# A change to a kernel

A Trainium2 kernel in raw Bass. Each change is traced through the code before it is run; then its result is given, and at the end why.

## The inputs

The reference program's inputs, by name, type and shape:

~~~text
x: float32 [16, 256, 256]
ctx_1024: float32 [16, 256, 256]
L0_attn_w_attn: float32 [768, 256]
L0_attn_w_proj: float32 [256, 256]
L0_xattn_W_diff: float32 [256, 256]
L0_xattn_b_diff: float32 [256]
L0_xattn_ln_g: float32 [256]
L0_xattn_ln_b: float32 [256]
L0_xattn_W1: float32 [1024, 256]
L0_xattn_b1: float32 [1024]
L0_xattn_W2: float32 [256, 1024]
L0_xattn_b2: float32 [256]
L0_ffn_w_router: float32 [256]
L0_ffn_W_qkv: float32 [768, 256]
L0_ffn_W_out: float32 [256, 256]
L0_ffn_g1: float32 [256]
L0_ffn_g2: float32 [256]
L0_ffn_W1: float32 [682, 256]
L0_ffn_W2: float32 [682, 256]
L0_ffn_W3: float32 [256, 682]
~~~

## The kernel

This version passes the check below. Parts that the changes do not touch are left out, as marked.

~~~python
from contextlib import ExitStack
import numpy as np
import concourse.bass as bass
from concourse import mybir
F32 = mybir.dt.float32
F32R = mybir.dt.float32r
BF16 = mybir.dt.bfloat16
ALU = mybir.AluOpType
ACT = mybir.ActivationFunctionType
AX = mybir.AxisListType
B, T, D = 16, 256, 256
P = 128
TT = T // P
DC = D // P
NH, HD = 16, 16
R = 128
MLP = 1024
FF = 682
# ... lines 19 to 26 left out
for _name, _n in (("ident", P), ("tri_ones", P), ("head_block", P),
                  ("tie_mask", TT * T), ("iota", 1), ("iota_row", P), ("even", 1), ("odd", 1),
# ... lines 29 to 34 left out
a_done+ b_up_1+ b_gelu_0+ a_normed b_mean b_glo_2+ a_kept+ c_dput+ c_xo+ b_ghi_0+ b_up_2+ c_h2tp+ b_down_0+
a_proj+ b_gelu_1+ b_glo_3+ b_ghi_1+ c_h2put+ a_yhi+ b_normed c_gate_0+ a_tlo b_gelu_2+ b_o+ b_up_3+ b_down_1+
# ... lines 37 to 39 left out
c_scat+ b_vq c_ylo+ c_normed a_kout a_k c_sbc c_done+ c_rscore a_rstd b_diff a_val b_log c_rank b_dtp a_vput
# ... lines 41 to 43 left out
b_fnormed a_state a_scput_4 c_etp_0 a_score_0 c_w1 c_w7 c_max_3 c_etput_0 b_hlo c_etput_1 c_exp_2 c_score_1
# ... lines 45 to 54 left out
        self.sem, self.per_row = sem, per_row
    def __call__(self, b, k=None):
        return self.sem, b * self.per_row + (self.per_row if k is None else k)
def first(b):
    return isinstance(b, int) and b == 0
# ... lines 60 to 74 left out
def decoder(nc, x, ctx_in, ctx_t, consts, vec_bc, vec_cols, w_a, w_proj, w_diff, w_1, w_2, w_cqk, w_cv, w_out, w_gu, w_3, out):
    ctx = ExitStack()
    with ctx:
# ... lines 78 to 95 left out
        wa = pair("w_attn", [P, DC, 3 * D])
        wp = pair("w_proj", [P, DC, D])
        wd = sb("w_diff", [P, DC, D])
        w1 = pair("w_mlp1", [P, DC, MLP])
        w2 = pair("w_mlp2", [P, MLP // P, D])
        wcv = sb("w_ffn_v", [P, DC, D])
        wo = sb("w_ffn_out", [P, DC, D])
        wgu = pair("w_ffn_gu", [P, DC, 2 * FF])
# ... lines 104 to 107 left out
        a_tr = pair("a_tr", [P, DC, T])
# ... lines 109 to 115 left out
        qT = sb("qT", [P, DC, T])
        qM = sb("qT_by_parity", [P, DC, TT, 2, P])
        kT = sb("kT", [P, DC, T])
# ... lines 119 to 130 left out
        b_s0 = pair("b_s0", [P, 512])
# ... lines 132 to 154 left out
        before = sb("before", [P, 3 * T], BF16)
        sel_t = sb("select_by_rank", [P, T], F32R)
# ... lines 157 to 159 left out
        c_hs = pair("c_hs", [P, DC, R])
# ... lines 161 to 183 left out
        bank = [ctx.enter_context(nc.psum_tensor(f"bank{n}", [P, 512], F32)) for n in range(8)]
        a0, a1, a2, b0, b1, c0, c1, c2 = bank
        A_SCORES = (a0, a1, a2, b1)
        loads = [
            *[(w_a[:, k, :], 3 * D, (wa[0][:, k, :], wa[1][:, k, :])) for k in range(DC)],
            (w_proj, DC * D, tuple(w[:, :, :].rearrange("p k n -> p (k n)") for w in wp)),
            *[(w_1[:, k, :], MLP, (w1[0][:, k, :], w1[1][:, k, :]), ln_g_col[:, k:k + 1]) for k in range(DC)],
            *[(w_2[:, 4 * k:4 * k + 4, :].rearrange("p k n -> p (k n)"), 4 * D,
               tuple(w[:, 4 * k:4 * k + 4, :].rearrange("p k n -> p (k n)") for w in w2)) for k in range(2)],
            *[(w_gu[:, k, h * FF:(h + 1) * FF], FF, tuple(w[:, k, h * FF:(h + 1) * FF] for w in wgu),
# ... lines 194 to 205 left out
        a_tp, a_thi, a_tlo, a_qk, a_qout, a_kout, a_phi, a_mask = (
            sig("a_tp"), sig("a_thi"), sig("a_tlo"), sig("a_qk", 2), sig("a_qout", 2), sig("a_kout", 2),
# ... lines 208 to 211 left out
        a_score, a_scput, a_att, a_y, a_yhi, a_ylo, a_proj, a_done = (
            sig("a_score", TT), sig("a_scput", 8), sig("a_att", TT), sig("a_y"), sig("a_yhi"), sig("a_ylo"),
            sig("a_proj"), sig("a_done"))
# ... lines 215 to 223 left out
        b_fmean, b_frstd, b_fnormed, b_fb2, b_htp, b_hhi, b_hlo = (
            sig("b_fmean", 2 * TT), sig("b_frstd", 2), sig("b_fnormed", TT), sig("b_fb2"), sig("b_htp"),
            sig("b_hhi"), sig("b_hlo"))
        b_up, b_gelu, b_ghi, b_glo, b_down = sig("b_up", 4), sig("b_gelu", 8), sig("b_ghi", 4), sig("b_glo", 4), sig("b_down", 4)
# ... lines 228 to 238 left out
        c_o, c_xo, c_h2put, c_h2rms, c_h2tp, c_h2hi, c_h2lo = (
            sig("c_o"), sig("c_xo"), sig("c_h2put", 2), sig("c_h2rms", 4), sig("c_h2tp"), sig("c_h2hi"), sig("c_h2lo"))
        c_gu, c_tanh, c_gate, c_gtp, c_gthi, c_gtlo, c_ff, c_y, c_yhi, c_ylo, c_scat, c_done = (
            sig("c_gu", 3), sig("c_tanh", 2), sig("c_gate", 4), sig("c_gtp", 2), sig("c_gthi", 2), sig("c_gtlo", 2),
            sig("c_ff"), sig("c_y"), sig("c_yhi"), sig("c_ylo"), sig("c_scat"), sig("c_done"))
# ... lines 244 to 256 left out
        GATE = ((c1, c2, 0, 3 * P), (c0, c1, 3 * P, FF - 3 * P))
        G_BANK = (c2, c0)
# ... lines 259 to 310 left out
        def _(pool):
            nc.gpsimd.memset(ones_bf[:, :], 1.0).then_inc(ones_set.sem, 1)
            pool.wait_ge(const_in.sem, 16)
            add_bc = lambda out_, in_, vec: nc.gpsimd.tensor_tensor(
                out_, in_, vec.unsqueeze(1).broadcast_to([P, TT, D]), ALU.add)
            def power(b, source, in_, eps, out_, done):
                pool.wait_ge(*source(b))
                pool.sem_inc(passed.sem, 1)
                nc.gpsimd.tensor_scalar(out_, in_, eps, None, ALU.add).then_inc(done.sem, 1)
                pool.wait_ge(*done(b, 1))
                nc.gpsimd.tensor_tensor(out_, out_, C["minus_half"][:, 0:out_.shape[1]], ALU.pow).then_inc(done.sem, 1)
            def a_rstd_(b):
                power(b, a_mean, a_mv[:, :, 1], LN_EPS, a_rs[:, :], a_rstd)
            def a_kept_(b):
                if not first(b):
# ... lines 326 to 330 left out
            def low(out_, full, high, done):
                nc.gpsimd.tensor_tensor(out_, full, high.bitcast(F32), ALU.subtract).then_inc(done.sem, 1)
            def a_ylo_(b):
                pool.wait_ge(*a_yhi(b))
                low(flat(a_tr[1][:, :, :]), flat(a_norm[:, :, :]), flat(a_tr[0][:, :, :]), a_ylo)
            def b_rstd_(b):
                power(b, b_mean, b_mv[:, :, 1], LN_EPS, b_rs[:, :], b_rstd)
            def b_kept_(b):
                pool.wait_ge(*a_done(b))
                if not first(b):
# ... lines 341 to 344 left out
            def b_qb_(b):
                pool.wait_ge(*b_normed(b))
                if not first(b):
# ... lines 348 to 356 left out
            def c_rstd_(b):
                if first(b):
# ... lines 359 to 365 left out
            def c_rms1_(b):
# ... lines 367 to 374 left out
                if not first(b):
                    pool.wait_ge(*c_sels(b - 1))
                nc.gpsimd.tensor_tensor(c_r1[:, :], c_ms[:, :], C["minus_half"], ALU.pow).then_inc(c_rms1.sem, 1)
            def c_h2rms_(b):
                pool.wait_ge(*c_h2put(b))
# ... lines 380 to 391 left out
        def _(act_e):
            act_in = nc.scalar.activation
            def copy(out_, in_, done, scale=1.0):
                act_in(out_, in_, ACT.Copy, scale=scale).then_inc(done.sem, 1)
# ... lines 396 to 411 left out
            def a_thi_(b):
                act_e.wait_ge(*a_tp(b))
                if not first(b):
                    act_e.wait_ge(*a_proj(b - 1))
                copy(flat(a_tr[0][:, :, :]), a0[:, :], a_thi)
            def a_qout_(b):
                act_e.wait_ge(*a_qk(b, 1))
                act_in(a_e0[:, :], a1[:, :], ACT.Exp).then_inc(a_qout.sem, 1)
                act_in(flat(qT[:, :, :]), a1[:, :], ACT.Relu).then_inc(a_qout.sem, 1)
            def a_kout_(b):
                act_e.wait_ge(*a_qk(b))
# ... lines 423 to 430 left out
            def a_kput_(b):
                act_e.wait_ge(*a_ktp(b))
                copy(k_tok[:, :], a1[:, 0:D], a_kput)
            def a_mask_(b):
                act_e.wait_ge(*a_phi(b))
                for m, mask in enumerate(("even", "odd")):
# ... lines 437 to 440 left out
            def a_yhi_(b):
                act_e.wait_ge(*a_y(b))
                copy(a_tr[0][:, :, :], a_norm[:, :, :], a_yhi)
            def b_vput_(b):
                act_e.wait_ge(*b_v(b))
                copy(vp[:, :, 0:D], b1[:, :].rearrange("p (t d) -> p t d", t=TT), b_vput)
# ... lines 447 to 449 left out
            def b_tanhk_(b):
                act_e.wait_ge(*ctx_in_s(b))
                if not first(b):
# ... lines 453 to 455 left out
            def b_tanhq_(b):
                act_e.wait_ge(*b_normed(b))
                if not first(b):
# ... lines 459 to 464 left out
            def b_dput_(b):
                act_e.wait_ge(*b_pairtp(b, 1))
                act_e.wait_ge(*b_ratio(b))
                copy(flat(prob[:, TT:2 * TT, :]), b0[:, :], b_pairput)
            def b_rput_(b):
                act_e.wait_ge(*b_pairtp(b))
                copy(flat(prob[:, 0:TT, :]), b1[:, :], b_pairput)
            def b_sexp_(b):
                act_e.wait_ge(*b_sid(b))
                act_in(flat(b_f1[:, :, :]), b0[:, :], ACT.Exp, scale=-1.0 / D ** 0.5).then_inc(b_sexp.sem, 1)
            def b_hhi_(b):
                act_e.wait_ge(*b_htp(b))
                copy(b_s0[0][:, :], b0[:, :], b_hhi)
            def gelu(j):
                def step(b):
                    act_e.wait_ge(*b_up(b, j + 1))
                    if j >= 2:
                        act_e.wait_ge(*b_glo(b, j - 1))
                    for n in range(2):
                        f = 2 * j + n
                        act_in(prob[:, 2 * (j % 2) + n, :], b0[:, n * T:(n + 1) * T], ACT.Gelu,
# ... lines 486 to 497 left out
            def c_qkput_(b):
                act_e.wait_ge(*c_qk(b))
                copy(flat(cq[:, :, :]), c2[:, 0:2 * R], c_qkput)
                for m, mask in enumerate(("even", "odd")):
                    copy(ck[:, :, m, :], c2[:, 2 * R:4 * R].rearrange("p (c r) -> p c r", c=DC), c_qkput, C[mask])
# ... lines 503 to 506 left out
            def c_exp_(g):
                def step(b):
# ... lines 509 to 511 left out
                    if g == 0 and not first(b):
                        act_e.wait_ge(*c_dinv(b - 1))
                    for j, (c, m) in enumerate(((0, 0), (0, 1), (1, 0), (1, 1))):
                        n, head = 4 * g + j, c * NH // DC + 2 * g + m
                        act_in(c_e[g % 2][:, j * R:(j + 1) * R], (c1, c2)[g % 2][:, j * R:(j + 1) * R], ACT.Exp,
# ... lines 517 to 527 left out
            def c_dput_(b):
                act_e.wait_ge(*c_dtp(b))
                copy(c_rden[:, :], c2[:, 0:D], c_dput)
            def c_h2put_(b):
                act_e.wait_ge(*c_xo(b))
                copy(c_h2[:, :], c2[:, 0:D], c_h2put)
                act_in(flat(c_hT[:, :, :]), c2[:, 0:D], ACT.Square, scale=1.0 / D ** 0.5, accum_out=c_sq2[:, :]) \
                    .then_inc(c_h2put.sem, 1)
            def c_h2hi_(b):
                act_e.wait_ge(*c_h2tp(b))
                copy(flat(c_hs[0][:, :, :]), c0[:, 0:D], c_h2hi)
            def c_yhi_(b):
                act_e.wait_ge(*c_y(b))
                copy(flat(c_hs[0][:, :, :]), c_h2[:, :], c_yhi)
            def c_tanh_(j):
                def step(b):
                    gate_bank, _, _, n = GATE[j]
                    act_e.wait_ge(*c_gu(b, j + 1))
# ... lines 546 to 562 left out
        def _(dve):
# ... lines 564 to 574 left out
            def low(out_, full, high, done):
                tt(out_, full, high.bitcast(F32), ALU.subtract).then_inc(done.sem, 1)
# ... lines 577 to 588 left out
            def a_mean_(b):
                dve.wait_ge(*x_in(b))
                if not first(b):
                    dve.wait_ge(*a_normed(b - 1))
                statistics(b, xin, a_st, a_mv, a_mean)
            def a_normed_(b):
                if not first(b):
# ... lines 596 to 598 left out
            def a_tlo_(b):
                dve.wait_ge(*a_thi(b))
                low(flat(a_tr[1][:, :, :]), a0[:, :], flat(a_tr[0][:, :, :]), a_tlo)
            def phi(out_, e, done):
                stt(out_, e, 1.0, out_, ALU.min, ALU.add).then_inc(done.sem, 1)
# ... lines 604 to 613 left out
            def a_csum_(b):
                dve.wait_ge(*a_phi(b))
                for c in range(DC):
                    nc.vector.tensor_tensor_scan(a_e1[:, c * T:(c + 1) * T], kT[:, c, :], kT[:, c, :], 0.0, ALU.add,
# ... lines 618 to 639 left out
            def a_done_(b):
                dve.wait_ge(*a_proj(b))
                dve.wait_ge(*a_kept(b))
                tt(flat(x1[:, :, :]), flat(x1[:, :, :]), a1[:, :], ALU.add).then_inc(a_done.sem, 1)
            def b_mean_(b):
                dve.wait_ge(*a_done(b))
                if first(b):
                    dve.wait_ge(vec_in.sem, 48)
                    dve.wait_ge(b1_fold.sem, DC)
                    tt(b1p[:, :], b0[:, 0:MLP // P], b1_col, ALU.add).then_inc(b1_ready.sem, 1)
                if not first(b):
                    dve.wait_ge(*b_normed(b - 1))
                statistics(b, x1, b_st, b_mv, b_mean)
            def b_normed_(b):
                if not first(b):
# ... lines 655 to 669 left out
            def b_vq_(b):
                dve.wait_ge(*b_vput(b))
                dve.wait_ge(*b_qb(b))
                tt(flat(qb[:, :, :]), b1[:, :], flat(qb[:, :, :]), ALU.add).then_inc(b_vq.sem, 1)
            def b_diff_(b):
                dve.wait_ge(*b_pnorm(b))
                if not first(b):
# ... lines 677 to 682 left out
            def b_fput_(b):
                dve.wait_ge(*b_vq(b))
                for t, bk in enumerate((b1, b0)):
                    dve.wait_ge(*b_fd(b, t + 1))
                    nc.vector.reciprocal(b_z[:, t:t + 1], bk[:, D:D + 1]).then_inc(b_zinv.sem, 1)
                    dve.wait_ge(*b_zinv(b, t + 1))
                    stt(b_f0[:, t, :], bk[:, 0:D], b_z[:, t:t + 1], qb[:, t, :], ALU.mult, ALU.add) \
# ... lines 690 to 695 left out
            def b_hlo_(b):
                dve.wait_ge(*b_hhi(b))
                low(b_s0[1][:, :], b0[:, :], b_s0[0][:, :], b_hlo)
# ... lines 699 to 704 left out
            def b_o_(b):
                dve.wait_ge(*b_down(b))
                dve.wait_ge(*b_fb2(b))
                tt(flat(b_f0[:, :, :]), b1[:, :], flat(qb[:, :, :]), ALU.add).then_inc(b_o.sem, 1)
# ... lines 709 to 723 left out
            def c_mean_(b):
                dve.wait_ge(*b_done(b))
                if first(b):
# ... lines 727 to 731 left out
            def c_normed_(b):
                if not first(b):
# ... lines 734 to 743 left out
            def c_before_(b):
                dve.wait_ge(*c_sbc(b))
                earlier, later = tie_mask[:, 0, :], tie_mask[:, 1, :]
                for out_, s, t, mask, op in ((before[:, 0:T], slice(0, T), 0, earlier, ALU.is_le),
                                             (before[:, 2 * T:3 * T], slice(0, T), 1, later, ALU.is_lt),
                                             (before[:, T:T + P], slice(0, P), 0, later[:, P:T], ALU.is_lt),
                                             (before[:, T + P:2 * T], slice(P, T), 1, earlier[:, 0:P], ALU.is_le)):
                    stt(out_, c0[:, s], c_sc[:, t:t + 1], mask, op, ALU.mult).then_inc(c_before.sem, 1)
            def c_sel_(b):
                dve.wait_ge(*c_rank(b))
                nc.vector.tensor_copy(c_rk[:, :], c1[:, T:T + TT]).then_inc(c_rkput.sem, 1)
# ... lines 755 to 759 left out
            def c_selu_(b):
                dve.wait_ge(*c_rkput(b))
                if not first(b):
                    dve.wait_ge(*c_scat(b - 1))
                ts(sel_t[:, :], c1[:, 0:T], C["iota"], None, ALU.is_equal).then_inc(c_selu.sem, 1)
                for t in range(TT):
                    ts(sel[:, t, :], C["iota_row"], c_rk[:, t:t + 1], None, ALU.is_equal).then_inc(c_selu.sem, 1)
                ts(c_ns[:, :], c_rk[:, :], R - 0.5, None, ALU.is_gt).then_inc(c_nsel.sem, 1)
            def c_ob_(b):
                dve.wait_ge(*c_nsel(b))
                if not first(b):
                    dve.wait_ge(*out_done(b - 1))
                for t in range(TT):
                    stt(ob[:, t, :], c_norm[:, t, :], c_ns[:, t:t + 1], x2[:, t, :], ALU.mult, ALU.add) \
                        .then_inc(c_ob.sem, 1)
            def c_max_(g):
                def step(b):
                    dve.wait_ge(*c_score(b, g // 2 + 1))
                    nc.vector.tensor_reduce(c_nmax[:, 4 * g:4 * g + 4], heads((c1, c2)[g % 2][:, :]), axis=AX.X,
                                            op=ALU.max, negate=True).then_inc(c_max.sem, 1)
                return step
            def c_dinv_(b):
                dve.wait_ge(*c_exp(b))
                nc.vector.reciprocal(c_rd[:, :], c_den[:, :]).then_inc(c_dinv.sem, 1)
            def c_o_(b):
                dve.wait_ge(*c_att(b))
                dve.wait_ge(*c_dput(b))
                tt(flat(c_hT[:, :, :]), c1[:, 0:D], c_rden[:, :], ALU.mult).then_inc(c_o.sem, 1)
            def c_h2lo_(b):
                dve.wait_ge(*c_h2hi(b))
                low(flat(c_hs[1][:, :, :]), c0[:, 0:D], flat(c_hs[0][:, :, :]), c_h2lo)
            def c_gate_(j):
                def step(b):
                    gate_bank, up_bank, at, n = GATE[j]
                    half = c_e[j][:, 0:n]
                    dve.wait_ge(*c_tanh(b, j + 1))
                    stt(half, half, 1.0, gate_bank[:, 0:n], ALU.add, ALU.mult).then_inc(c_gate.sem, 1)
                    dve.wait_ge(*c_gate(b, 2 * j + 1))
                    if j:
                        dve.wait_ge(*c_gu(b))
                    else:
                        dve.wait_ge(*c_h2rms(b))
                    stt(act[:, at:at + n], half, c_r2q[:, 0:1], up_bank[:, 0:n], ALU.mult, ALU.mult) \
                        .then_inc(c_gate.sem, 1)
                return step
            def c_gtlo_(j):
                def step(b):
                    dve.wait_ge(*c_gthi(b, j + 1))
                    low(flat(act_t[1][:, 3 * j:3 * j + 3, :]), G_BANK[j][:, 0:3 * P],
                        flat(act_t[0][:, 3 * j:3 * j + 3, :]), c_gtlo)
                return step
            def c_y_(b):
                dve.wait_ge(*c_ff(b))
                dve.wait_ge(*c_h2put(b))
                tt(c_h2[:, :], c1[:, 0:D], c_h2[:, :], ALU.add).then_inc(c_y.sem, 1)
            def c_ylo_(b):
                dve.wait_ge(*c_yhi(b))
                low(flat(c_hs[1][:, :, :]), c_h2[:, :], flat(c_hs[0][:, :, :]), c_ylo)
            def c_done_(b):
                dve.wait_ge(*c_scat(b))
                dve.wait_ge(*c_ob(b))
                tt(flat(ob[:, :, :]), flat(ob[:, :, :]), c2[:, :], ALU.add).then_inc(c_done.sem, 1)
            for buf in (*vM, *cv):
                nc.vector.memset(buf[:], 0.0).then_inc(v_zero.sem, 1)
            nc.vector.memset(vp[:, :, D:D + 1], -1.0).then_inc(v_zero.sem, 1)
            dve.wait_ge(v_zero.sem, 5)
            dve.wait_ge(const_in.sem, 16)
            nc.vector.tensor_copy(ident_bf[:, :], ident).then_inc(v_zero.sem, 1)
            tt(mask_bf[:, :], tri, ident, ALU.subtract).then_inc(v_zero.sem, 1)
            dve.wait_ge(v_zero.sem, 7)
            ts(mask_bf[:, :], mask_bf[:, :], NEG, None, ALU.mult).then_inc(v_zero.sem, 1)
            rounds(dve, named(a_mean_, a_normed_, a_tlo_, a_phi_q_, a_phi_k_, a_sput_, a_csum_, a_kq_, a_dinv_, a_y_,
                              a_done_, b_mean_, b_normed_, b_pnorm_, b_vq_, b_diff_, b_ratio_, b_fput_,
                              b_fmean_, b_fnormed_, b_hlo_, b_o_,
                              b_omean_, b_onormed_, b_done_, c_mean_, c_normed_, c_rscore_, c_before_,
                              c_sel_, c_selu_, c_ob_, c_dinv_, c_o_, c_h2lo_, c_y_, c_ylo_, c_done_)
                   | {f"a_scput_{g}": a_scput_(g) for g in range(8)}
                   | {f"b_glo_{j}": gelu_lo(j) for j in range(4)} | {f"c_max_{g}": c_max_(g) for g in range(4)}
                   | {f"c_gate_{j}": c_gate_(j) for j in range(2)} | {f"c_gtlo_{j}": c_gtlo_(j) for j in range(2)},
                   split_weights)
        @block.tensor
# ... lines 841 to 846 stand in the diff
                        last = mm(out_, lhs(p, k), rhs(q, k), start=a == 0 and k == 0, stop=a == 2 and k == n - 1)
                return last
            def transposes(bank_, src, n_out, n_in):
                for o in range(n_out):
                    for i in range(n_in):
                        at = (o * n_in + i) * P
                        last = nc.tensor.transpose(bank_[:, at:at + P], src[:, i, o * P:(o + 1) * P], ident)
                return last
            def weights(b, n):
                if first(b):
                    pe.wait_ge(raw_lo.sem, n)
            def a_tp_(b):
                if not first(b):
                    pe.wait_ge(*a_y(b - 1))
                pe.wait_ge(*a_normed(b))
                transposes(a0, a_norm, DC, TT).then_inc(a_tp.sem, 1)
            def by_features(which, bk):
                for m in range(DC):
                    last = split_product(bk[:, m * T:(m + 1) * T],
                                         lambda p, k: wa[p][:, k, which * D + m * P:which * D + (m + 1) * P],
                                         lambda p, k: a_tr[p][:, k, :], DC)
                return last
# ... lines 869 to 878 stand in the diff
                weights(b, LOADS_A)
                pe.wait_ge(*a_thi(b))
                pe.wait_ge(*a_tlo(b))
                for t in range(TT):
                    last = split_product(a0[:, t * D:(t + 1) * D], lambda p, k: a_tr[p][:, k, t * P:(t + 1) * P],
                                         lambda p, k: wa[p][:, k, 2 * D:3 * D], DC)
                last.then_inc(a_val.sem, 1)
            def a_ktp_(b):
                pe.wait_ge(*a_phi(b))
                pe.wait_ge(*a_qout(b))
                transposes(a1, kT, 1, DC).then_inc(a_ktp.sem, 1)
            def a_state_(b):
                pe.wait_ge(*a_kput(b))
                pe.wait_ge(*a_vput(b))
                pe.wait_ge(*a_kout(b))
                for c in range(DC):
                    cs = slice(c * P, (c + 1) * P)
                    last = mm(a2[:, cs], k_tok[:, cs], v0[:, cs], start=True, stop=True)
                last.then_inc(a_state.sem, 1)
            def a_den_(b):
                pe.wait_ge(*a_kq(b))
                pe.wait_ge(*a_vput(b))
                for c in range(DC):
                    last = mm(a0[:, c * T:(c + 1) * T], C["head_block"], a_e0[:, c * T:(c + 1) * T], start=True, stop=True)
                last.then_inc(a_den.sem, 1)
            GROUP = ((0, 0), (0, 1), (1, 0), (1, 1))
            def a_score_(t):
                def step(b):
                    if t == 0:
                        pe.wait_ge(*a_mask(b))
                        pe.wait_ge(*a_dput(b))
                        pe.wait_ge(*a_kput(b))
                        pe.wait_ge(*a_sput(b))
                        if not first(b):
                            pe.wait_ge(*b_fput(b - 1))
                    else:
                        pe.wait_ge(*a_scput(b, 4))
                    for c in range(DC):
                        for n in range(4):
                            r = 32 * n
                            last = mm(A_SCORES[n][:, 2 * c * P:2 * (c + 1) * P], kT[r:r + 32, c, t * P:(t + 1) * P],
                                       qM[r:r + 32, c, t, :, :].rearrange("p m q -> p (m q)"), start=True, stop=True)
                    last.then_inc(a_score.sem, 1)
                return step
            def a_att_(t):
                def step(b):
                    if t == 0:
                        pe.wait_ge(*a_vput(b))
                        pe.wait_ge(*a_scput(b, 5))
                    else:
                        for c in range(DC):
                            mm(a0[:, c * T + P:(c + 1) * T], state[:, c * P:(c + 1) * P], qT[:, c, P:2 * P],
                               start=c == 0, stop=False, skip_group_check=True)
                        pe.wait_ge(*a_scput(b))
                    for j, (c, m) in enumerate(GROUP):
                        for n in range(4):
                            r = 32 * n
                            last = mm(a0[r:r + 32, c * T + t * P:c * T + (t + 1) * P],
                                       vM[m][:, t, c * P + r:c * P + r + 32],
                                       A_MASKED[t][n][:, j * P:(j + 1) * P], start=t == 0 and m == 0,
                                       stop=m == 1, skip_group_check=True)
                    last.then_inc(a_att.sem, 1)
# ... lines 941 to 951 stand in the diff
                    n = next(upcoming)
                    if n in FOLD:
                        pe.wait_ge(vec_in.sem, 48)
                        pe.wait_ge(raw_in[n % NRAW].sem, 16 * (n // NRAW + 1))
                        for f in range(MLP // P):
                            last = mm(b0[:, f:f + 1], raw[:, n % NRAW, f * P:(f + 1) * P],
                                      ln_b_col[:, FOLD[n]:FOLD[n] + 1], start=FOLD[n] == 0 and f == 0,
                                      stop=FOLD[n] == DC - 1, skip_group_check=True)
                        last.then_inc(b1_fold.sem, 1)
            def b_v_(b):
                pe.wait_ge(*ctx_t_in(b))
                if first(b):
                    pe.wait_ge(wd_in.sem, 16)
                    pe.wait_ge(*a_scput(b))
                else:
                    pe.wait_ge(*b_o(b - 1))
                for t in range(TT):
                    for k in range(DC):
                        last = mm(b1[:, t * D:(t + 1) * D], b_f1[:, k, t * P:(t + 1) * P], wd[:, k, :], start=k == 0,
                                  stop=k == DC - 1)
                last.then_inc(b_v.sem, 1)
            def b_dtp_(b):
                pe.wait_ge(*b_diff(b))
                if first(b):
                    pe.wait_ge(b1_ready.sem, 1)
                else:
                    pe.wait_ge(*b_gelu(b - 1))
                transposes(b0, b_f0, DC, TT).then_inc(b_pairtp.sem, 1)
            def b_rtp_(b):
                pe.wait_ge(*b_ratio(b))
                pe.wait_ge(*b_vq(b))
                transposes(b1, b_f1, DC, TT).then_inc(b_pairtp.sem, 1)
            def b_sid_(b):
                pe.wait_ge(*b_pairput(b))
                for m in range(TT):
                    for k in range(DC):
                        last = mm(b0[:, m * T:(m + 1) * T], prob[:, k, m * P:(m + 1) * P], prob[:, TT + k, :],
                                  start=k == 0, stop=k == DC - 1)
                last.then_inc(b_sid.sem, 1)
            def b_fd_(b):
                pe.wait_ge(*b_sexp(b))
                for t, bk in enumerate((b1, b0)):
                    for m in range(TT):
                        last = mm(bk[:, 0:D + 1], b_f1[:, m, t * P:(t + 1) * P], vp[:, m, 0:D + 1], start=m == 0,
                                  stop=m == TT - 1)
                    last.then_inc(b_fd.sem, 1)
            def b_htp_(b):
                pe.wait_ge(*b_fnormed(b))
                transposes(b0, prob, DC, TT).then_inc(b_htp.sem, 1)
            def mlp_up(j):
                def step(b):
                    if j == 0:
                        weights(b, LOADS_A + LOADS_B)
                        pe.wait_ge(*b_hhi(b))
# ... lines 1006 to 1016 stand in the diff
                    part = (b_s2, b_s1)[j % 2]
                    if j == 0:
# ... lines 1019 to 1032 stand in the diff
                pe.wait_ge(*c_rscore(b))
                if not first(b):
                    pe.wait_ge(*c_gtlo(b - 1))
                for t in range(TT):
                    last = nc.tensor.transpose(c0[:, t * P:(t + 1) * P], c_sc[:, t:t + 1].broadcast_to([P, P]), ident)
                last.then_inc(c_sbc.sem, 1)
            def c_rank_(b):
                pe.wait_ge(*c_before(b))
                if not first(b):
                    pe.wait_ge(*c_y(b - 1))
                pieces = ((slice(0, T), slice(0, T)), (slice(0, T), slice(2 * T, 3 * T)), (slice(0, P), slice(T, T + P)),
                          (slice(P, T), slice(T + P, 2 * T)))
                for n, (tokens, s) in enumerate(pieces):
                    mm(c1[:, tokens], ones_bf[:, :], before[:, s], start=n == 0, stop=n == 3, skip_group_check=True)
                for t, starts in enumerate(((0, 2 * T, T), (P, 2 * T + P, T + P))):
                    for n, at in enumerate(starts):
                        last = mm(c1[:, T + t:T + t + 1], before[:, at:at + P], ones_bf[:, 0:1], start=False,
                                  stop=n == 2, skip_group_check=True)
                last.then_inc(c_rank.sem, 1)
            def c_ht_(b):
                pe.wait_ge(*c_sels(b))
                for c in range(DC):
                    for t in range(TT):
                        last = mm(c0[:, c * R:(c + 1) * R], c_norm[:, t, c * P:(c + 1) * P], sel_s[:, t, :],
                                  start=t == 0, stop=t == TT - 1)
                last.then_inc(c_ht.sem, 1)
            def c_qk_(b):
                pe.wait_ge(*c_hput(b))
                if first(b):
                    pe.wait_ge(w_scaled.sem, 3 * DC)
                else:
                    pe.wait_ge(*c_done(b - 1))
                for m in range(2 * DC):
                    for k in range(DC):
                        last = mm(c2[:, m * R:(m + 1) * R], wcqk[:, k, m * P:(m + 1) * P], c_hT[:, k, :],
                                  start=k == 0, stop=k == DC - 1)
                last.then_inc(c_qk.sem, 1)
            def c_v_(b):
                pe.wait_ge(*c_hput(b))
                if first(b):
                    pe.wait_ge(w_scaled.sem, 3 * DC)
                for k in range(DC):
                    last = mm(c0[:, 0:D], c_hT[:, k, :], wcv[:, k, :], start=k == 0, stop=k == DC - 1)
                last.then_inc(c_v.sem, 1)
            def c_score_(p):
                def step(b):
                    if p == 0:
                        pe.wait_ge(*c_qkput(b))
                        pe.wait_ge(*c_selu(b))
                    else:
                        pe.wait_ge(*c_exp(b, 8))
                    for bk in (c1, c2):
                        mm(heads(bk[:, :]), ident_bf[:, :], mask_bf[:, :].unsqueeze(1).broadcast_to([P, 4, P]),
                           start=True, stop=False, skip_group_check=True)
                    for c in range(DC):
                        for n, bk in ((2 * p, c1), (2 * p + 1, c2)):
                            r = 32 * n
                            last = mm(bk[:, 2 * c * R:2 * (c + 1) * R], cq[r:r + 32, c, :],
                                      ck[r:r + 32, c, :, :].rearrange("p m k -> p (m k)"), start=False, stop=True,
                                      skip_group_check=True)
                    last.then_inc(c_score.sem, 1)
                return step
            def c_etp_(g):
                def step(b):
                    pe.wait_ge(*c_exp(b, 4 * g + 4))
                    if g == 0:
                        pe.wait_ge(*c_vput(b))
                    else:
                        pe.wait_ge(*c_etput(b, g))
                    for j in range(4):
                        last = nc.tensor.transpose(c0[:, j * R:(j + 1) * R], c_e[g % 2][:, j * R:(j + 1) * R], ident)
                    last.then_inc(c_etp.sem, 1)
                return step
            def c_att_(b):
                pe.wait_ge(*c_etput(b))
                for j, (c, m) in enumerate(GROUP):
                    for n in range(4):
                        r = 32 * n
                        last = mm(c1[r:r + 32, c * R:(c + 1) * R], cv[m][:, c * P + r:c * P + r + 32],
                                  c_et[n][:, j * R:(j + 1) * R], start=j == 0, stop=m == 1, skip_group_check=True)
                last.then_inc(c_att.sem, 1)
            def c_dtp_(b):
                pe.wait_ge(*c_dbc(b))
                for c in range(DC):
                    last = nc.tensor.transpose(c2[:, c * R:(c + 1) * R], c_rden[:, c * P:(c + 1) * P], ident)
                last.then_inc(c_dtp.sem, 1)
            def c_xo_(b):
                pe.wait_ge(*c_selu(b))
                pe.wait_ge(*c_dput(b))
                for t in range(TT):
                    mm(c2[:, 0:D], sel[:, t, :], c_norm[:, t, :], start=t == 0, stop=False, skip_group_check=True)
                pe.wait_ge(*c_o(b))
                if first(b):
                    pe.wait_ge(w_plain.sem, 32)
                for k in range(DC):
                    last = mm(c2[:, 0:D], c_hT[:, k, :], wo[:, k, :], start=False, stop=k == DC - 1,
                              skip_group_check=True)
                last.then_inc(c_xo.sem, 1)
            def c_h2tp_(b):
                pe.wait_ge(*c_h2put(b, 1))
# ... lines 1133 to 1138 stand in the diff
                                     lambda p, k: wgu[p][:, k, which * FF + at:which * FF + at + n], DC)
# ... lines 1140 to 1149 stand in the diff
                pe.wait_ge(*c_gate(b, 1))
                gate_product(c1, 1, 1).then_inc(c_gu.sem, 1)
            def c_gtp_(j):
                def step(b):
                    pe.wait_ge(*c_gate(b, 2 * j + 2))
                    for f in range(3):
                        at = (3 * j + f) * P
                        last = nc.tensor.transpose(G_BANK[j][:, f * R:(f + 1) * R], act[:, at:at + P], ident)
                    last.then_inc(c_gtp.sem, 1)
                return step
# ... lines 1160 to 1169 stand in the diff
                    if j:
                        last.then_inc(c_ff.sem, 1)
# ... lines 1172 to 1182 stand in the diff
            pe.wait_ge(v_zero.sem, 8)
            rounds(pe, named(a_tp_, a_q_, a_k_, a_val_, a_ktp_, a_state_, a_den_, a_proj_, b_v_, b_dtp_, b_rtp_, b_sid_, b_fd_, b_htp_, c_sbc_, c_rank_, c_ht_, c_qk_, c_v_, c_att_, c_dtp_, c_xo_, c_h2tp_, c_scat_, c_gu_0_,
                             c_gu_1_, c_gu_2_)
                   | {f"a_score_{t}": a_score_(t) for t in range(TT)} | {f"a_att_{t}": a_att_(t) for t in range(TT)}
                   | {f"b_up_{j}": mlp_up(j) for j in range(4)} | {f"b_down_{j}": mlp_down(j) for j in range(4)}
                   | {f"c_score_{g}": c_score_(g) for g in range(2)} | {f"c_etp_{g}": c_etp_(g) for g in range(4)}
                   | {f"c_gtp_{j}": c_gtp_(j) for j in range(2)} | {f"c_ff_{j}": c_ff_(j) for j in range(2)},
                   fold_bias)
def constants():
    p = np.arange(P)
    t = np.arange(T)
    c = np.zeros((P, NCONST), np.float32)
    c[:, CONST["ident"]] = p[:, None] == p[None]
    c[:, CONST["tri_ones"]] = p[:, None] <= p[None]
    c[:, CONST["head_block"]] = p[:, None] // HD == p[None] // HD
    c[:, CONST["tie_mask"]] = np.concatenate([p[:, None] < t[None], P + p[:, None] > t[None]], 1)
    c[:, CONST["iota"]] = p[:, None]
    c[:, CONST["iota_row"]] = p[None]
    even = (p // HD % 2 == 0).astype(np.float32)[:, None]
    c[:, CONST["even"]], c[:, CONST["odd"]] = even, 1 - even
    c[:, CONST["minus_half"]] = -0.5
    c[:, CONST["den_eps"]] = DEN_EPS
    return c
def kernel(**inputs):
    import concourse.bacc as bacc
    from concourse.bass_utils import run_bass_kernel_spmd
    a = {k: np.asarray(v) for k, v in inputs.items()}
    def by_input(w, n_in):
        return np.ascontiguousarray(w.T.reshape(n_in, P, w.shape[0]).transpose(1, 0, 2))
    def column(v):
        return v.reshape(-1, P).T
    w3 = np.zeros((D, FFP), np.float32)
    w3[:, :FF] = a["L0_ffn_W3"]
    gu = np.concatenate([a["L0_ffn_W1"], a["L0_ffn_W2"]], 0)
    by_row = [a[f"L0_{n}"] for n in ("xattn_ln_g", "xattn_ln_b", "xattn_b2", "xattn_b_diff", "ffn_w_router")]
    by_col = [a[f"L0_{n}"] for n in ("xattn_ln_g", "xattn_ln_b", "ffn_g1", "ffn_g2", "xattn_b1")]
    arrays = {
        "x": a["x"].reshape(B * T, D),
        "ctx": a["ctx_1024"].reshape(B * T, D),
        "ctx_t": np.ascontiguousarray(a["ctx_1024"].transpose(0, 2, 1)).reshape(B * D, T),
        "consts": constants(),
        "vec_bc": np.ascontiguousarray(np.broadcast_to(np.stack(by_row)[None], (P, 5, D))),
        "vec_cols": np.ascontiguousarray(np.concatenate([column(v) for v in by_col], 1)),
        "w_a": by_input(a["L0_attn_w_attn"], DC),
        "w_proj": by_input(a["L0_attn_w_proj"], DC).reshape(P, -1),
        "w_diff": by_input(a["L0_xattn_W_diff"], DC),
        "w_1": by_input(a["L0_xattn_W1"], DC),
        "w_2": by_input(a["L0_xattn_W2"], MLP // P),
        "w_cqk": by_input(a["L0_ffn_W_qkv"][:2 * D], DC),
        "w_cv": by_input(a["L0_ffn_W_qkv"][2 * D:], DC),
        "w_out": by_input(a["L0_ffn_W_out"], DC),
        "w_gu": by_input(gu, DC),
        "w_3": by_input(w3, FFP // P),
    }
    nc = bacc.Bacc("TRN2", target_bir_lowering=False, num_devices=1)
    args = [nc.dram_tensor(f"in_{k}", v.shape, F32, kind="ExternalInput").ap() for k, v in arrays.items()]
    out = nc.dram_tensor("out_0", (B * T, D), F32, kind="ExternalOutput").ap()
    decoder(nc, *args, out)
    r = run_bass_kernel_spmd(nc, [{f"in_{k}": v for k, v in arrays.items()}], core_ids=[0])
    return r.results[0]["out_0"].reshape(B, T, D)
~~~

## The check

Each version is built for the chip and then run in the instruction-level simulator with its race detector on. The run must end, and the outputs must be finite and agree with the reference within bounds. A version can fail by a data race, a semaphore race, a deadlock, NaN or inf, wrong values, a read of memory that it has not written, or a refusal by the build. The simulator fills memory that was never written with NaN and refuses most reads of bytes that still belong to an earlier tile.

## Change 1, to the kernel above

~~~diff
--- before.py
+++ after.py
@@ -841,6 +841,15 @@
         def _(pe):
             mm = nc.tensor.matmul
             PASSES = ((0, 0), (0, 1), (1, 0))
+            HIGH_LEFT, LOW_LEFT = ((0, 0), (0, 1)), ((1, 0),)
+            HIGH_RIGHT, LOW_RIGHT = ((0, 0), (1, 0)), ((0, 1),)
+            def some_passes(passes, outs, lhs, rhs, n, begin=False, end=False):
+                for a, (p, q) in enumerate(passes):
+                    for o, out_ in enumerate(outs):
+                        for k in range(n):
+                            last = mm(out_, lhs(o, p, k), rhs(o, q, k), start=begin and a == 0 and o == 0 and k == 0,
+                                      stop=end and a == len(passes) - 1 and k == n - 1, skip_group_check=True)
+                return last
             def split_product(out_, lhs, rhs, n):
                 for a, (p, q) in enumerate(PASSES):
                     for k in range(n):
@@ -869,10 +878,13 @@
             def a_q_(b):
                 weights(b, LOADS_A)
                 pe.wait_ge(*a_thi(b))
+                if not first(b):
+                    pe.wait_ge(*a_done(b - 1))
+                args = ([a1[:, m * T:(m + 1) * T] for m in range(DC)], lambda m, p, k: wa[p][:, k, m * P:(m + 1) * P],
+                        lambda m, p, k: a_tr[p][:, k, :], DC)
+                some_passes(HIGH_RIGHT, *args, begin=True)
                 pe.wait_ge(*a_tlo(b))
-                if not first(b):
-                    pe.wait_ge(*a_done(b - 1))
-                by_features(0, a1).then_inc(a_qk.sem, 1)
+                some_passes(LOW_RIGHT, *args, end=True).then_inc(a_qk.sem, 1)
             def a_k_(b):
                 by_features(1, a2).then_inc(a_qk.sem, 1)
             def a_val_(b):
@@ -941,11 +953,11 @@
                 return step
             def a_proj_(b):
                 pe.wait_ge(*a_yhi(b))
+                args = ([a1[:, t * D:(t + 1) * D] for t in range(TT)],
+                        lambda t, p, k: a_tr[p][:, k, t * P:(t + 1) * P], lambda t, p, k: wp[p][:, k, :], DC)
+                some_passes(HIGH_LEFT, *args, begin=True)
                 pe.wait_ge(*a_ylo(b))
-                for t in range(TT):
-                    last = split_product(a1[:, t * D:(t + 1) * D], lambda p, k: a_tr[p][:, k, t * P:(t + 1) * P],
-                                         lambda p, k: wp[p][:, k, :], DC)
-                last.then_inc(a_proj.sem, 1)
+                some_passes(LOW_LEFT, *args, end=True).then_inc(a_proj.sem, 1)
             upcoming = iter(range(len(loads)))
             def fold_bias(count):
                 for _ in range(count):
@@ -1006,11 +1018,10 @@
                         pe.wait_ge(*b_hlo(b))
                     else:
                         pe.wait_ge(*b_gelu(b, 2 * j))
-                    for n in range(2):
-                        f = 2 * j + n
-                        last = split_product(b0[:, n * T:(n + 1) * T], lambda p, k: w1[p][:, k, f * P:(f + 1) * P],
-                                             lambda p, k: b_s0[p][:, k * T:(k + 1) * T], DC)
-                    last.then_inc(b_up.sem, 1)
+                    args = ([b0[:, n * T:(n + 1) * T] for n in range(2)],
+                            lambda n, p, k: w1[p][:, k, (2 * j + n) * P:(2 * j + n + 1) * P],
+                            lambda n, p, k: b_s0[p][:, k * T:(k + 1) * T], DC)
+                    some_passes(HIGH_RIGHT + LOW_RIGHT, *args, begin=True, end=True).then_inc(b_up.sem, 1)
                 return step
             def mlp_down(j):
                 def step(b):
@@ -1019,14 +1030,13 @@
                         pe.wait_ge(*b_fput(b))
                         if not final(b):
                             pe.wait_ge(*a_scput(b + 1))
+                    args = ([b1[:, t * D:(t + 1) * D] for t in range(TT)],
+                            lambda t, p, n: part[p][:, n * T + t * P:n * T + (t + 1) * P],
+                            lambda t, p, n: w2[p][:, 2 * j + n, :], 2)
                     pe.wait_ge(*b_ghi(b, j + 1))
+                    some_passes(HIGH_LEFT, *args, begin=j == 0)
                     pe.wait_ge(*b_glo(b, j + 1))
-                    for t in range(TT):
-                        for a, (p, q) in enumerate(PASSES):
-                            for n in range(2):
-                                last = mm(b1[:, t * D:(t + 1) * D], part[p][:, n * T + t * P:n * T + (t + 1) * P],
-                                          w2[q][:, 2 * j + n, :], start=j == 0 and t == 0 and a == 0 and n == 0,
-                                          stop=j == 3 and a == 2 and n == 1, skip_group_check=True)
+                    last = some_passes(LOW_LEFT, *args, end=j == 3)
                     last.then_inc(b_down.sem, 1)
                 return step
             def c_sbc_(b):
@@ -1133,6 +1143,9 @@
                 for c in range(DC):
                     last = nc.tensor.transpose(c0[:, c * R:(c + 1) * R], c_h2[:, c * P:(c + 1) * P], ident)
                 last.then_inc(c_h2tp.sem, 1)
+            GATE_ARGS = [(bk[:, 0:GATE[0][3]], lambda p, k: c_hs[p][:, k, :],
+                          lambda p, k, w=w: wgu[p][:, k, w * FF + GATE[0][2]:w * FF + GATE[0][2] + GATE[0][3]])
+                         for w, bk in enumerate((c1, c2))]
             def gate_product(bk, which, j):
                 at, n = GATE[j][2:]
                 return split_product(bk[:, 0:n], lambda p, k: c_hs[p][:, k, :],
@@ -1140,10 +1153,17 @@
             def c_gu_0_(b):
                 weights(b, len(loads))
                 pe.wait_ge(*c_h2hi(b))
+                pe.wait_ge(*c_h2put(b))
+                for a, (p, q) in enumerate(HIGH_LEFT):
+                    for bk, lhs, rhs in GATE_ARGS:
+                        for k in range(DC):
+                            mm(bk, lhs(p, k), rhs(q, k), start=a == 0 and k == 0, stop=False, skip_group_check=True)
                 pe.wait_ge(*c_h2lo(b))
-                pe.wait_ge(*c_h2put(b))
-                gate_product(c1, 0, 0)
-                gate_product(c2, 1, 0).then_inc(c_gu.sem, 1)
+                for p, q in LOW_LEFT:
+                    for bk, lhs, rhs in GATE_ARGS:
+                        for k in range(DC):
+                            last = mm(bk, lhs(p, k), rhs(q, k), start=False, stop=k == DC - 1, skip_group_check=True)
+                last.then_inc(c_gu.sem, 1)
             def c_gu_1_(b):
                 gate_product(c0, 0, 1).then_inc(c_gu.sem, 1)
             def c_gu_2_(b):
@@ -1160,10 +1180,11 @@
             def c_ff_(j):
                 def step(b):
                     pe.wait_ge(*c_gthi(b, j + 1))
-                    pe.wait_ge(*c_gtlo(b, j + 1))
                     if j == 0:
                         pe.wait_ge(*c_gate(b))
-                    for a, (p, q) in enumerate(PASSES):
+                    for a, (p, q) in enumerate(HIGH_LEFT + LOW_LEFT):
+                        if a == 2:
+                            pe.wait_ge(*c_gtlo(b, j + 1))
                         for k in range(3 * j, 3 * j + 3):
                             last = mm(c1[:, 0:D], act_t[p][:, k, :], w3[q][:, k, :], start=j == 0 and a == 0 and k == 0,
                                       stop=j == 1 and a == 2 and k == 5, skip_group_check=True)
@@ -1172,11 +1193,12 @@
                 return step
             def c_scat_(b):
                 pe.wait_ge(*c_yhi(b))
-                pe.wait_ge(*c_ylo(b))
-                for t in range(TT):
-                    for part in range(2):
+                for part in range(2):
+                    if part == 1:
+                        pe.wait_ge(*c_ylo(b))
+                    for t in range(TT):
                         last = mm(c2[:, t * D:(t + 1) * D], sel_t[:, t * P:(t + 1) * P], flat(c_hs[part][:, :, :]),
-                                  start=part == 0, stop=part == 1)
+                                  start=part == 0 and t == 0, stop=part == 1, skip_group_check=True)
                 last.then_inc(c_scat.sem, 1)
             pe.wait_ge(const_in.sem, 16)
             pe.wait_ge(ones_set.sem, 1)
~~~

### Trace

1. The hunks, in order.
   - `some_passes` and four pass tuples are added on the tensor engine.
   - `a_q_` fills a1 in two parts, around `a_tlo`.
   - `a_proj_` fills a1 around `a_ylo`.
   - `mlp_up` fills b0 through `some_passes`, with its waits unchanged.
   - `mlp_down` fills b1 around `b_glo`.
   - `GATE_ARGS` is new, and `c_gu_0_` fills c1 and c2 around `c_h2lo`.
   - `c_ff_` moves the `c_gtlo` wait to pass 2 (bank c1).
   - `c_scat_` swaps its loops, moves the `c_ylo` wait, and gives only one start (bank c2).

2. `some_passes`, start flag. `start=begin and a == 0 and o == 0 and k == 0` gives one start for two outputs. In `a_q_` the outputs are a1 columns 0:256 and 256:512, which together are 2 KiB, one bank. Does output 1 add onto old sums? The Trainium skill's PSUM page says that a starting matmul clears the written bits of its whole 2 KiB bank in the quadrants it writes, and that a later matmul overwrites where the bit is clear. Both outputs cover 128 partitions. The order is o0k0 (start), o0k1 (add), o1k0 (bit clear, overwrite), o1k1 (add), and pass 1 then adds to both. The sum is right.

3. `some_passes`, end. With `end=True`, stop is set at the last pass and k = n-1 for each output. In a split call the first part has `end=False` and the second has `begin=False`, so nothing is cleared between the parts. The second call returns its last matmul, which carries the increment. Matmuls complete in program order on this engine, so that increment covers the earlier ones.

4. `a_q_`, operands. HIGH_RIGHT is (0,0),(1,0): lhs `wa[0]`, `wa[1]`; rhs `a_tr[0]`. Only `a_tr[0]` must be ready, and `pe.wait_ge(*a_thi(b))` precedes. LOW_RIGHT is (0,1), `wa[0]` with `a_tr[1]`, after `a_tlo`. The three products equal the old PASSES set. Both halves of `wa` come under `weights(b, LOADS_A)`, which also stays first.

5. `a_q_`, bank. Which accesses to a1 might still be open before `a_tlo(b)`? For b = 0 only a0 has been used, by `a_tp_`. For b = 1 the last writer is `a_proj_(0)` and its reader is `a_done_(0)`; the wait `a_done(b - 1)` now stands before the first matmul. For b = 15 it is the same with `a_done(14)`. `a_tlo_` itself reads a0 and `a_tr[0]`, so it touches neither a1 nor anything written here. `a_k_` and `a_val_` come after the `a_tlo` wait in PE order if the printed dependence is kept: `a_val_` states its own wait, and `a_k_` has none, relying as before on `a_q_`. The schedule itself is partly left out, but it is not changed.

6. `a_proj_`. HIGH_LEFT is (0,0),(0,1): `a_tr[0]` with `wp[0]`, `wp[1]`. `a_yhi` writes `a_tr[0]`. Is a1 free before `a_ylo`? Its last use was scores, read by the `a_scput` steps; `a_att_` for t = 1 waits for the full `a_scput(b)` on PE before this. `a_kput_` read a1 before the scores, which wait on `a_kput`. `a_ylo_` on Pool reads `a_norm` and `a_tr[0]`, writes `a_tr[1]`, and touches no PSUM. `a_tr[1]` is read only after its wait. `a_thi_(b+1)` waits on `a_proj(b)`, incremented by the final LOW_LEFT matmul, so neither half is overwritten early.

7. `mlp_up`. The lambda is `w1[p][:, k, (2 * j + n) * P:...]`, where n is the output index and j is bound by the closure `mlp_up(j)`. For j = 0, outputs 0 and 1 use feature blocks 0 and 1; for j = 3, blocks 6 and 7. The rhs is `b_s0[q][:, k*T:(k+1)*T]`. At j = 0 both `b_hhi` and `b_hlo` are awaited; later `b_gelu(b, 2 * j)` says both halves of b0 were read, so clearing the whole bank on the first matmul harms no pending read.

8. `mlp_down`, flags. For j = 0, `begin=True` starts at t = 0, k = 0, and t = 1 overwrites on clear bits. For j = 1, 2, 3 all starts are false and b1 accumulates. The interleaved `b_up` steps start in b0, a different bank, so their clears do not reach b1. Stops come at j = 3 only, as before.

9. `mlp_down`, order. HIGH_LEFT reads `part[0]` after `b_ghi(b, j + 1)`, and `w2[0]`, `w2[1]`. Could the removed `b_glo` precondition have protected b1 or `w2`? For b1, `b_fput(b)` and `a_scput(b + 1)` are both waited on before it at j = 0. For `w2`, the wait is `weights(b, LOADS_A + LOADS_B)` in `mlp_up(0)`; the constants' values are left out, but no other wait of the B stage names these loads, while `b_glo` is a subtract of activations and not a weight signal. The concurrent `b_glo` step only reads `part[0]`. The wait on `b_glo` then covers `part[1]`, and the increment follows it.

10. `GATE_ARGS`. `w=w` binds the weight index at definition; lhs needs no w. `GATE[0]` is (c1, c2, 0, 384), so w = 0 gives c1 with columns 0:384 and w = 1 gives c2 with 682:1066, the same as `gate_product(c1, 0, 0)` and `(c2, 1, 0)`. GATE is defined earlier, and 384 columns fit a bank.

11. `c_gu_0_`. Each bank gets a start at a = 0, k = 0, which is needed because they are two banks. `c_h2hi` covers `c_hs[0]`. `c_h2put(b)`, the full count 2, covers the two ACT reads of c2 and now stands before the first matmul. c1's last reader `c_o_` was awaited in `c_xo_`. `c_h2lo_` reads c0 and not the written banks. `c_hs[1]` is used only after its wait, and `c_gu_1_`, which overwrites c0, still follows that wait. The increment sits on the last c2 matmul, after all of c1's.

12. `c_ff_`. HIGH_LEFT + LOW_LEFT equals PASSES in order. Passes 0 and 1 read `act_t[0]`; pass 2 reads `act_t[1]`, exactly where `if a == 2` waits. At j = 0, `c_gate(b)` clears c1 of its reader. `c_gtlo_` reads c2 or c0, so no bank meets. The start and stop expressions still hit a = 0 and a = 2.

13. `c_scat_`. The order is part 0 t 0 (start), part 0 t 1 (clear bit, overwrite), then part 1 twice adding. Keeping a second start at t = 1 would not have mattered in part 0, but none is given. Is c2 free before `c_ylo`? Its readers `c_gthi` and `c_gtlo` of group 0 were awaited in `c_ff_`. `c_yhi` covers `c_hs[0]`, and the `c_ylo` wait precedes the first part 1 matmul. `c_ylo_` only reads `c_hs[0]` and `c_h2`.

14. Could there be a cycle? The moved waits remain within the same steps and no step gains a signal, so each step completes under the same set of conditions. The increment counts per step (`a_qk`, `b_up`, `b_down`, `c_gu`, `c_ff`, `c_scat`) are unchanged, one each per call.

15. Weighing. No fault was found. The riskiest new access is the second output's first write without a start, in a1, b0 and c2; the whole-bank clear from the first start matmul closes it. Among the early reads, the closest is `c_gu_0_` writing c2, closed by `pe.wait_ge(*c_h2put(b))` ahead of the matmuls. The changed summation order alters only rounding. The forecast is a pass.

Verdict before the run: it passes the check (chance of passing: 93 in 100).

### Result

The version passed the check. It also gave the right result on a Trainium2 chip.

## Why change 1 passed

A near version failed with a data race:

~~~text
PsumBankConflict: PSUM bank conflict (core 0): PE WRITE(bank3) and the earlier DVE READ(bank3) both use PSUM bank 3, partitions 0-31, and nothing orders them: the earlier instruction is DVE instruction #89 and engine PE is only synchronized with DVE instructions through #87.
Prior Instruction I-1500 : DVE TensorTensor wait:S[b_hhi]>=1 out=[dt.float32r@b_s0_lo_set:[[512, 128], [1, 512]]] in=[dt.float32@bank3_set:[[512, 128], [1, 512]], dt.float32@b_s0_hi_set:[[512, 128], [1, 512]]] op=AluOpType.subtract  update:S[b_hlo]++1
[cut]
~~~

From that version to this one:

~~~diff
--- before.py
+++ after.py
@@ -1016,4 +1016,5 @@
                         weights(b, LOADS_A + LOADS_B)
                         pe.wait_ge(*b_hhi(b))
+                        pe.wait_ge(*b_hlo(b))
                     else:
                         pe.wait_ge(*b_gelu(b, 2 * j))
@@ -1021,8 +1022,5 @@
                             lambda n, p, k: w1[p][:, k, (2 * j + n) * P:(2 * j + n + 1) * P],
                             lambda n, p, k: b_s0[p][:, k * T:(k + 1) * T], DC)
-                    some_passes(HIGH_RIGHT, *args, begin=True)
-                    if j == 0:
-                        pe.wait_ge(*b_hlo(b))
-                    some_passes(LOW_RIGHT, *args, end=True).then_inc(b_up.sem, 1)
+                    some_passes(HIGH_RIGHT + LOW_RIGHT, *args, begin=True, end=True).then_inc(b_up.sem, 1)
                 return step
             def mlp_down(j):
~~~

The easiest place to break was `mlp_up(0)`. Its high-part products need only `b_s0[0]`, yet they write b0, which `b_hlo_` is still reading: `low(b_s0[1][:, :], b0[:, :], b_s0[0][:, :], b_hlo)`. The kept line `pe.wait_ge(*b_hlo(b))`, ahead of the first matmul, protects the bank as well as the low operand.

The near version moved that wait between the HIGH_RIGHT and LOW_RIGHT calls. The bank list makes bank3 b0. The message names I-1500, the DVE subtract that reads bank3 and updates `b_hlo`, as unordered with a PE write there. PE was synchronized only through DVE #87, and the read was #89. The PE instruction is not named; it is likely a first HIGH_RIGHT matmul.

The other split steps write other banks than the pending subtract reads: `a_tlo_` reads a0 while a1 fills, `c_h2lo_` reads c0 while c1 and c2 fill, and `c_ylo_` reads no PSUM. The deciding rule, that two engines must be ordered on a PSUM bank and quadrant, comes from the message and the Trainium skill's PSUM page on bank collisions. Chip harm from the near version is not run, but that page reports a hardware error and wrong data.

The trace in hindsight. The forecast was right. Step 7 decided it, with "both `b_hhi` and `b_hlo` are awaited", but never said that `b_hlo_` reads b0; step 15 ranked other accesses as riskiest. Step 13 is false: "would not have mattered in part 0". A start at t = 1 clears the whole bank's bits, so the next part 1 matmul at t = 0 overwrites the high product. Step 14 is false: "one each per call". `c_ff_` increments only under `if j:`, so two calls give one increment. Step 9's "only reads `part[0]`" rests on the unprinted low-part step, and step 6 rests on unprinted `a_scput` bodies. The result supports the single starts and early bank writes.

To carry over. When a wait for a low-part subtract is moved past the first matmuls of a split product, check whether that subtract still reads the PSUM bank those matmuls write, as well as whether its output is needed yet.
